# A change to a kernel

A Trainium2 kernel in raw Bass. Each change is traced through the code before it is run; then its result is given, and at the end why.

## The inputs

From the reference program:

~~~python
kernel_name = 'mk_xattn_ffn_d2_seqx_r4_4a14dd'
~~~

The reference program's inputs, by name, type and shape:

~~~text
x: float32 [8, 256, 512]
ctx_1024: float32 [8, 256, 256]
mask_BxS2_bf1: bool [8, 256]
L0_xattn_Wq: float32 [512, 2048]
L0_xattn_Wk: float32 [256, 2048]
L0_xattn_Wv: float32 [256, 2048]
L0_xattn_Wo: float32 [2048, 512]
L0_xattn_gq: float32 [128]
L0_xattn_gk: float32 [128]
L0_ffn_gate_w: float32 [2048, 512]
L0_ffn_gate_b: float32 [2048]
L0_ffn_val_w: float32 [2048, 512]
L0_ffn_val_b: float32 [2048]
L0_ffn_out_w: float32 [512, 2048]
L0_ffn_out_b: float32 [512]
L1_xattn_Wq: float32 [512, 2048]
L1_xattn_Wk: float32 [256, 1024]
L1_xattn_Wv: float32 [256, 1024]
L1_xattn_Wo: float32 [2048, 512]
L1_ffn_lut: float32 [16]
L1_ffn_gate_idx: int32 [1376, 512]
L1_ffn_up_idx: int32 [1376, 512]
L1_ffn_down_idx: int32 [512, 1376]
~~~

## The kernel

This version passes the check below. Parts that the changes do not touch are left out, as marked.

~~~python
from contextlib import ExitStack
import concourse.bass as bass
from concourse import mybir
F32, F16, BF16 = mybir.dt.float32, mybir.dt.float16, mybir.dt.bfloat16
I32, U8 = mybir.dt.int32, mybir.dt.uint8
ALU = mybir.AluOpType
ACT = mybir.ActivationFunctionType
AX = mybir.AxisListType.X
RMAX = bass.bass_isa.ReduceOp.max
RADD = bass.bass_isa.ReduceOp.add
ds = bass.ds
P = 128
T, D = 2048, 512
B, S = 8, 256
C = 256
H = 16
F0 = 2048
F1 = 1376
NT, KD, KC, ST = T // P, D // P, C // P, S // P
HG = 4
NG = H // HG
# ... lines 22 to 37 left out
class Scope(ExitStack):
    def __init__(self, nc, stage):
        super().__init__()
        self.nc, self.stage, self.sems = nc, stage, []
    def sb(self, name, shape, dt=F32):
        return self.enter_context(self.nc.sbuf_tensor(f"{self.stage}_{name}", shape, dt))
    def ps(self, name, shape, dt=F32):
        return self.enter_context(self.nc.psum_tensor(f"{self.stage}_{name}", shape, dt))
    def sem(self, name):
        self.sems.append(self.enter_context(self.nc.semaphore(f"{self.stage}_{name}")))
        return self.sems[-1]
    def zero_semaphores(self):
        self.callback(lambda: [self.nc.sync.sem_clear(sem) for sem in self.sems])
# ... lines 51 to 61 left out
class Chain:
    def __init__(self, eng, sem, start=0):
        self.eng, self.sem, self.n = eng, sem, start
    def __call__(self, ins):
        self.n += 1
        ins.then_inc(self.sem, 1)
        self.eng.wait_ge(self.sem, self.n)
# ... lines 69 to 71 left out
def load_inputs(nc, io, g):
    with Scope(nc, "load") as s:
        ctx32 = s.sb("ctx32", [P, KC, T])
        mask8 = s.sb("mask8", [P, T], U8)
        top = s.sb("top", [P, 2])
        gall = s.sb("gall", [P, 2])
        gain2 = s.sb("gain2", [P, 2])
        s_ctx, s_x, s_small = s.sem("ctx"), s.sem("x"), s.sem("small")
        s_top, s_all, s_dve, s_ident, s_hi = s.sem("top"), s.sem("all"), s.sem("dve"), s.sem("ident"), s.sem("hi")
        s_scale = s.sem("scale")
        s.zero_semaphores()
        block = s.enter_context(nc.Block())
        @block.sync
        def _(sp):
            sp.dma_start(ctx32[:, :, :], io["ctxT"].rearrange("(k p) t -> p k t", p=P)).then_inc(s_ctx, 16)
            for n in range(4):
                sp.dma_start(g.x[:, 4 * n:4 * n + 4, :],
                             io["x"].rearrange("(t p) d -> p t d", p=P)[:, 4 * n:4 * n + 4, :]).then_inc(s_x, 16)
            sp.wait_ge(s_x, 64)
        @block.scalar
        def _(act):
            act.dma_start(gain2[:, :], io["gains"]).then_inc(s_small, 16)
            act.dma_start(mask8[:, :], io["mask"].rearrange("(a n) -> a n", a=1).broadcast_to([P, T])).then_inc(s_small, 16)
            act.wait_ge(s_scale, 1)
            for k in range(KC):
                nc.scalar.activation(g.cT[:, HI, k, :], ctx32[:, k, :], ACT.Copy,
                                     scale=g.ctx_scale[:, 0:1]).then_inc(s_hi, 1)
        @block.gpsimd
        def _(pool):
            for m in (g.ident32, g.ident16):
                nc.gpsimd.memset(m[:, :], 0.0).then_inc(s_ident, 1)
            nc.gpsimd.memset(g.minus_half[:, :], -0.5)
            pool.wait_ge(s_ident, 2)
            for m in (g.ident32, g.ident16):
                nc.gpsimd.affine_select(out=m[:, :], in_=m[:, :], compare_op=ALU.not_equal, fill=1.0, base=0,
                                        pattern=[[-1, P]], channel_multiplier=1).then_inc(s_ident, 1)
            pool.wait_ge(s_top, 2)
            nc.gpsimd.partition_all_reduce(gall[:, :], top[:, :], P, RMAX).then_inc(s_all, 1)
            pool.wait_ge(s_ident, 4)
        @block.vector
        def _(dve):
            link = Chain(dve, s_dve)
            dve.wait_ge(s_small, 32)
            link(nc.vector.tensor_tensor(g.gain[:, :], gain2[:, 0:1], gain2[:, 1:2], ALU.mult))
            nc.vector.tensor_reduce(top[:, 1:2], g.gain[:, :], AX, ALU.max,
                                    apply_absolute_value=True).then_inc(s_top, 1)
            nc.vector.tensor_scalar(g.mask_add[:, :], mask8[:, :], MASKED, -MASKED, ALU.mult, ALU.add)
            link(nc.vector.tensor_reduce(g.any_valid[:, :], mask8[:, :].rearrange("p (b k) -> p b k", b=B), AX, ALU.max))
            dve.wait_ge(s_ctx, 16)
            nc.vector.tensor_reduce(top[:, 0:1], ctx32[:, :, :].rearrange("p k t -> p (k t)"), AX, ALU.max,
                                    apply_absolute_value=True).then_inc(s_top, 1)
            dve.wait_ge(s_all, 1)
            power_scales(nc.vector, link, g.ctx_scale[:, 0:2], g.ctx_inv[:, 0:2], gall[:, :])
            nc.vector.engine_nop().then_inc(s_scale, 1)
            link(nc.vector.tensor_scalar(g.gain[:, :], g.gain[:, :], g.ctx_scale[:, 1:2], 0.125, ALU.mult, ALU.mult))
            link(nc.vector.tensor_scalar(g.coef0[:, :], g.ctx_inv[:, 1:2], 8.0 / RMS_UP / float(P) ** 0.5, None, ALU.mult))
            for k in range(KC):
                dve.wait_ge(s_hi, k + 1)
                link(nc.vector.scalar_tensor_tensor(out=g.cT[:, LO, k, :], in0=ctx32[:, k, :],
                                                    scalar=g.ctx_scale[:, 0:1], in1=g.cT[:, HI, k, :],
                                                    op0=ALU.mult, op1=ALU.subtract))
def normalize_all(nc, g, xT, stage, prefetch=None, measure=None):
    G = 4
    with Scope(nc, stage) as s:
# ... lines 136 to 140 left out
        s_stats, s_aggr, s_var, s_rstd = s.sem("stats"), s.sem("aggr"), s.sem("var"), s.sem("rstd")
        s_passed = s.sem("passed")
        s_xn, s_turned, s_hi, s_lo = s.sem("xn"), s.sem("turned"), s.sem("hi"), s.sem("lo")
        s.zero_semaphores()
        block = s.enter_context(nc.Block())
        def columns(half, t):
            return xT[:, half, :, ds(t * P, P)]
        if prefetch:
            @block.sync
            def _(sp):
                prefetch(sp)
        @block.gpsimd
        def _(pool):
            for i in range(NT // G):
                pool.wait_ge(s_aggr, G * i + G)
                group = rstd[:, G * i:G * i + G]
                nc.gpsimd.tensor_scalar(group, mean_var[:, G * i:G * i + G, 1], EPS, None, ALU.add).then_inc(s_var, 1)
                pool.wait_ge(s_var, i + 1)
                nc.gpsimd.tensor_tensor(group, group, g.minus_half[:, 0:G], ALU.pow).then_inc(s_rstd, 1)
        @block.vector
        def _(dve):
# ... lines 162 to 187 left out
            for i in range(last + 1):
# ... lines 189 to 191 left out
                if i == last and measure:
                    measure(dve)
# ... lines 194 to 197 left out
        @block.tensor
        def _(pe):
            pe.sem_inc(s_turned, G)
            with pe.Fori(0, NT // G) as i:
                for n in range(G):
                    t = G * i + n
                    pe.wait_ge(s_xn, t + 1)
                    pe.wait_ge(s_lo, t + 1)
                    for k in range(KD):
                        mm = nc.tensor.transpose(bank[n][:, k, :], xn[:, n, k * P:(k + 1) * P], g.ident32[:, :])
                    mm.then_inc(s_turned, 1)
        @block.scalar
        def _(act):
            with act.Fori(0, NT // G) as i:
                for n in range(G):
                    t = G * i + n
# ... lines 214 to 220 stand in the diff
    NI = NG * B
    pieces = [KD, KC * WK // 512, KC * WK // 512, HG]
    starts = [sum(pieces[:n]) for n in range(5)]
    NP = starts[4]
# ... lines 225 to 233 stand in the diff
            wq, wk, wv, wo = io["wq"][layer], io["wk"][layer], io["wv"][layer], io["wo"][layer]
            for m, (w, width) in enumerate(((wq, HG * P), (wk, WK), (wv, WK))):
                rows = KD if m == 0 else KC
                sp.dma_start(stage[:, starts[m] * 512:starts[m + 1] * 512].rearrange("p (k c) -> p k c", k=rows),
                             w.rearrange("(k p) n -> p k n", p=P)[:, :, ds(group * width, width)]).then_inc(s_stage, 16)
            sp.dma_start(stage[:, starts[3] * 512:].rearrange("p (k c) -> p k c", k=HG),
                         wo.rearrange("(h p) n -> p h n", p=P)[:, ds(group * HG, HG), :]).then_inc(s_stage, 16)
        def look(dve, group, n):
            dve.wait_ge(s_stage, 64 * (group + 1))
            nc.vector.tensor_reduce(tops[:, ds(n, 1)], stage[:, ds(n * 512, 512)], AX, ALU.max,
                                    apply_absolute_value=True).then_inc(s_look, 1)
        normalize_all(nc, g, xT, f"l{layer}n", prefetch=lambda sp: load(sp, 0),
                      measure=lambda dve: [look(dve, 0, n) for n in range(NP)])
        s = top
        all_tops = s.sb("all_tops", [P, NP])
# ... lines 249 to 251 left out
        piece_scale = s.sb("piece_scale", [P, NP])
# ... lines 253 to 269 left out
        bias = s.sb("bias", [P, HG, ST])
# ... lines 271 to 277 left out
        s_passed = s.sem("passed")
        s_tops, s_prep, s_whi, s_wlo = (s.sem(n) for n in ("tops", "prep", "whi", "wlo"))
        s_proj, s_square, s_sum, s_var, s_root, s_rnorm, s_natural = (
            s.sem(n) for n in ("proj", "square", "sum", "var", "root", "rnorm", "natural"))
        s_turned, s_qk_hi, s_qk_lo, s_v_hi, s_v_lo = (s.sem(n) for n in ("turned", "qk_hi", "qk_lo", "v_hi", "v_lo"))
        s_score, s_masked, s_max, s_bias, s_exp, s_recip, s_recip2, s_norm = (
            s.sem(n) for n in ("score", "masked", "max", "bias", "exp", "recip", "recip2", "norm"))
        s_pt, s_pt_hi, s_pt_lo, s_att, s_att_hi, s_att_lo, s_y, s_x = (
            s.sem(n) for n in ("pt", "pt_hi", "pt_lo", "att", "att_hi", "att_lo", "y", "x"))
        s.zero_semaphores()
        block = s.enter_context(nc.Block())
        PREP = 4 + 4 + 4 + (9 if rms else 6)
        def w_piece(par, part, n, a=0, b=512):
            return W[:, ds(par, 1), part, n * 512 + a:n * 512 + b].rearrange("p a c -> p (a c)")
        def w_q(par, part, k, a=0, b=512):
            return w_piece(par, part, starts[0] + k, a, b)
        def w_kv(par, part, which, k, a=0, b=WK):
# ... lines 295 to 298 left out
        NPROJ = 6 if rms else 4
# ... lines 300 to 313 left out
        def xt(part, k, b, tt=None):
# ... lines 315 to 317 left out
        def ct(part, k, b, tt=None):
# ... lines 319 to 321 left out
        def pe_project(pe, a, b, par, n):
# ... lines 323 to 345 left out
            mm.then_inc(s_proj, 1)
# ... lines 347 to 413 left out
        def pe_body(pe, i, parB, bA, parA, new_weights=None):
# ... lines 415 to 418 left out
            if new_weights is not None:
                pe.wait_ge(s_wlo, new_weights)
# ... lines 421 to 467 left out
        def act_exp(act, i, h, parB):
            act.wait_ge(s_bias, 4 * i + h + 1)
# ... lines 470 to 472 left out
            for qt in range(ST):
                src = score_ps[h % 2][:, qt, :] if rms else masked[:, h % 2, qt, :]
                ins = nc.scalar.activation(probs[:, h % 2, qt, :], src, ACT.Exp, bias=bias[:, h, qt:qt + 1],
                                           scale=g.coef0[:, 0:1] if rms else factor[:, ds(parB, 1), 4],
                                           accum_out=rowsum[:, h, qt:qt + 1])
            ins.then_inc(s_exp, 1)
        def act_square(act, a, n):
            act.wait_ge(s_proj, 6 * a + n + 1)
            act.wait_ge(s_sum, 4 * a + n - 1)
# ... lines 482 to 501 left out
        def act_qk(act, a, n):
# ... lines 503 to 507 left out
            else:
                act.wait_ge(s_proj, 4 * a + n + 1)
# ... lines 510 to 519 left out
        def act_v(act, a, n):
            act.wait_ge(s_proj, NPROJ * a + NPROJ - NV + n + 1)
# ... lines 522 to 587 left out
        def dve_bias(dve, i, h, b, parB):
# ... lines 589 to 592 left out
            else:
                dve.wait_ge(s_exp, 4 * i + h - 1)
                nc.vector.tensor_tensor(masked[:, h % 2, :, :], score_ps[h % 2][:, :, :],
                                        g.mask_add[:, ds(b * S, S)].unsqueeze(1).broadcast_to([P, ST, S]),
                                        ALU.add).then_inc(s_masked, 1)
# ... lines 598 to 602 left out
            nc.vector.tensor_scalar(bias[:, h, :], negmax[:, h, :],
                                    g.coef0[:, 0:1] if rms else factor[:, ds(parB, 1), 4],
                                    None, ALU.mult).then_inc(s_bias, 1)
# ... lines 606 to 615 left out
        def dve_sum(dve, a, n, par):
            dve.wait_ge(s_square, 4 * a + n + 1)
            nc.vector.tensor_reduce(sums[:, n, :], square[:, n % 2, :, :], AX, ALU.add).then_inc(s_sum, 1)
            dve.wait_ge(s_sum, 4 * a + n + 1)
            nc.vector.tensor_scalar(variance[:, n, :], sums[:, n, :], factor[:, ds(par, 1), n // 2], EPS,
                                    ALU.mult, ALU.add).then_inc(s_var, 1)
# ... lines 622 to 640 left out
        def dve_qk(dve, a, n):
            dve.wait_ge(s_qk_hi, QKL * a + n + 1)
            src = turn_ps[n % 2] if rms else proj_ps[n % 2]
# ... lines 644 to 654 left out
        def dve_output(dve, i, tt, b, par):
# ... lines 656 to 658 left out
            nc.vector.scalar_tensor_tensor(out=xt_, in0=out_ps[tt][:, :], scalar=factor[:, ds(par, 1), 5],
                                           in1=xt_, op0=ALU.mult, op1=ALU.add).then_inc(s_x, 1)
# ... lines 661 to 693 left out
        def split_lo(dve, group, par, n, done):
            dve.wait_ge(s_whi, done)
            nc.vector.scalar_tensor_tensor(out=W[:, ds(par, 1), LO, ds(n * 512, 512)].rearrange("p a c -> p (a c)"),
                                           in0=stage[:, ds(n * 512, 512)], scalar=piece_scale[:, ds(n, 1)],
                                           in1=W[:, ds(par, 1), HI, ds(n * 512, 512)].rearrange("p a c -> p (a c)"),
                                           op0=ALU.mult, op1=ALU.subtract).then_inc(s_wlo, 1)
# ... lines 700 to 800 left out
        def pool_tops(pool, group):
            pool.wait_ge(s_look, NP * (group + 1))
            settle(pool, s_passed)
            nc.gpsimd.partition_all_reduce(all_tops[:, :], tops[:, :], P, RMAX).then_inc(s_tops, 1)
        primed = {"pe": ((s_proj, NPROJ), (s_turned, 4), (s_score, 4), (s_pt, 4), (s_att, 2), (s_y, 2)),
                  "act": ((s_square, 4), (s_pt_hi, 4), (s_qk_hi, QKL), (s_v_hi, NV), (s_exp, 4), (s_att_hi, 2)),
                  "dve": ((s_sum, 4), (s_var, 4), (s_rnorm, 4), (s_natural, 4), (s_qk_lo, QKL), (s_v_lo, NV),
                          (s_pt_lo, 4), (s_att_lo, 2), (s_x, 2), (s_masked, 4), (s_max, 4), (s_bias, 4),
                          (s_recip, 4), (s_recip2, 4)),
                  "pool": ((s_norm, 4), (s_root, 4))}
        def prime(eng, name):
            for sem, count in primed[name]:
                eng.sem_inc(sem, count)
        def groups(eng, body, prepare=None, extra_look=None, extra_split=None):
            with eng.Fori(0, NG - 1) as hg:
# ... lines 816 to 822 left out
            with eng.Fori(0, B - 1) as b:
                body((NG - 1) * B + b + 1, b, (NG - 1) % 2, b + 1, (NG - 1) % 2, None)
            body(NI, B - 1, (NG - 1) % 2, None, None, None)
        @block.sync
        def _(sp):
            with sp.Fori(1, NG) as group:
# ... lines 829 to 834 stand in the diff
            pe.wait_ge(s_wlo, NP)
            for n in range(NPROJ):
                pe_project(pe, 1, 0, 0, n)
            if rms:
                for n in range(4):
                    pe_turn_qk(pe, 1, n)
            pe_scores(pe, 1, 0)
            pe_scores(pe, 1, 1)
            def body(i, b, parB, bA, parA, _, hg=None):
                pe_body(pe, i, parB, bA, parA, None if hg is None else (hg + 2) * NP)
            groups(pe, body)
        @block.scalar
        def _(act):
            prime(act, "act")
            for n in range(NP):
                split_hi(act, 0, 0, n)
            if rms:
                for n in range(4):
                    act_square(act, 1, n)
                act_v(act, 1, 0)
                act_v(act, 1, 1)
            for n in range(QKL):
                act_qk(act, 1, n)
            if not rms:
                act_v(act, 1, 0)
            act_exp(act, 1, 0, 0)
            act_exp(act, 1, 1, 0)
            def body(i, b, parB, bA, parA, extra, hg=None):
                act_body(act, i, parB, bA is not None, parA, extra)
            def extra_split(group, b):
                for n in range(PER_SPLIT):
                    split_hi(act, group, group % 2, (b - LOOK) * PER_SPLIT + n)
            groups(act, body, extra_split=extra_split)
        @block.vector
        def _(dve):
# ... lines 870 to 892 left out
            def extra_split(group, b):
                for n in range(PER_SPLIT):
                    piece = (b - LOOK) * PER_SPLIT + n
                    split_lo(dve, group, group % 2, piece, group * NP + piece + 1)
            groups(dve, body, prepare=lambda group: prepare_scales(dve, group, group % 2),
                   extra_look=extra_look, extra_split=extra_split)
        @block.gpsimd
        def _(pool):
            prime(pool, "pool")
            pool_tops(pool, 0)
            if rms:
                for n in range(4):
                    pool_root(pool, 1, n)
            pool_norm(pool, 1, 0)
            pool_norm(pool, 1, 1)
# ... lines 908 to 976 stand in the diff
        rstd = s.sb("rstd", [P, 1])
        xn = s.sb("xn", [P, D])
        xi = s.sb("xi", [P, D])
        xq = s.sb("xq", [P, D], BF16)
        xqT = s.sb("xqT", [P, 2, KD, P], BF16)
        small = s.sb("small", [P, 16])
# ... lines 983 to 991 stand in the diff
        gate_ps = [s.ps(f"gate{n}", [P, 512]) for n in range(2)]
        val_ps = [s.ps(f"val{n}", [P, 512]) for n in range(2)]
        turn_ps = [s.ps(f"turn{n}", [P, 8, P], BF16) for n in range(2)]
        xturn_ps = s.ps("xturn", [P, KD, P], BF16)
        out_ps = s.ps("out", [P, D])
        (s_bias, s_stats, s_aggr, s_var, s_rstd, s_xn, s_xmax, s_xclip, s_xrec, s_xs, s_fac, s_xi, s_xq, s_xt, s_xqT,
         s_biased) = (
            s.sem(n) for n in ("bias", "stats", "aggr", "var", "rstd", "xn", "xmax", "xclip", "xrec", "xs", "fac", "xi",
                               "xq", "xt", "xqT", "biased"))
        (s_gate, s_val, s_pre, s_silu, s_v, s_hid, s_hmax, s_htop, s_hclip, s_hrec, s_hs, s_hfac, s_hi, s_hq, s_ht,
         s_hqT, s_out, s_x, s_magic) = (
            s.sem(n) for n in ("gate", "val", "pre", "silu", "v", "hid", "hmax", "htop", "hclip", "hrec", "hs", "hfac",
                               "hi", "hq", "ht", "hqT", "out", "x", "magic"))
        s_passed = s.sem("passed")
        block = s.enter_context(nc.Block())
# ... lines 1007 to 1013 stand in the diff
            return g.x[:, ds(t - 1, 1), :].rearrange("p a d -> p (a d)")
        primed = {"pe": ((s_xt, 1), (s_gate, 4), (s_val, 4), (s_ht, 2), (s_out, 1)),
                  "act": ((s_xq, 1), (s_xqT, 1), (s_silu, 4), (s_hi, 4), (s_hq, 4), (s_hqT, 2)),
                  "dve": ((s_stats, 1), (s_aggr, 1), (s_xn, 1), (s_xmax, 1), (s_xclip, 1), (s_xrec, 1), (s_xs, 1),
                          (s_fac, 2), (s_xi, 1), (s_pre, 4), (s_v, 4), (s_hmax, 4), (s_htop, 1), (s_hclip, 1),
                          (s_hrec, 1), (s_hs, 1), (s_hfac, 1), (s_x, 1)),
                  "pool": ((s_var, 1), (s_rstd, 1), (s_hid, 4), (s_biased, 1))}
        def prime(eng, name):
            for sem, count in primed[name]:
                eng.sem_inc(sem, count)
        @block.vector
        def _(dve):
# ... lines 1026 to 1039 left out
            def input_max(t):
                dve.wait_ge(s_xn, t + 1)
                dve.wait_ge(s_fac, 2 * t)
                nc.vector.tensor_reduce(small[:, 0:1], xn[:, :], AX, ALU.max,
                                        apply_absolute_value=True).then_inc(s_xmax, 1)
# ... lines 1045 to 1056 left out
            def input_round(t):
                dve.wait_ge(s_xs, t + 1)
                dve.wait_ge(s_xq, t)
                nc.vector.tensor_scalar(xi[:, :], xn[:, :], small[:, 2:3], ROUND, ALU.mult, ALU.add).then_inc(s_xi, 1)
            def fac(t, n):
                return small[:, ds(4 + 2 * (t % 2) + n, 1)]
            def pre_act(t, c):
                if c == 0:
                    dve.wait_ge(s_fac, 2 * t + 2)
# ... lines 1066 to 1078 stand in the diff
                dve.wait_ge(s_htop, t)
                nc.vector.tensor_reduce(hmax[:, c:c + 1], hid[:, c * 512:(c + 1) * 512], AX, ALU.max,
                                        apply_absolute_value=True).then_inc(s_hmax, 1)
            def hidden_scale(t):
                dve.wait_ge(s_hmax, 4 * t + 4)
                dve.wait_ge(s_hfac, t)
                nc.vector.tensor_reduce(small[:, 8:9], hmax[:, :], AX, ALU.max).then_inc(s_htop, 1)
# ... lines 1086 to 1094 left out
            def output(t):
# ... lines 1096 to 1098 left out
                nc.vector.scalar_tensor_tensor(out=x_tile(t), in0=out_ps[:, :], scalar=small[:, ds(12 + t % 2, 1)],
                                               in1=x_tile(t), op0=ALU.mult, op1=ALU.add).then_inc(s_x, 1)
            def step(k, ahead=True, behind=True):
# ... lines 1102 to 1134 left out
            dve.wait_ge(s_bias, 48)
# ... lines 1136 to 1144 left out
        def _(pool):
            def root(t):
                pool.wait_ge(s_aggr, t + 1)
                settle(pool, s_passed)
                nc.gpsimd.tensor_scalar(rstd[:, :], mean_var[:, 1:2], EPS, None, ALU.add).then_inc(s_var, 1)
# ... lines 1150 to 1157 left out
            def add_bias(t):
                pool.wait_ge(s_xn, t + 1)
                nc.gpsimd.tensor_tensor(x_tile(t), x_tile(t), obias[:, :], ALU.add).then_inc(s_biased, 1)
            def step(k, ahead=True):
# ... lines 1162 to 1171 left out
            pool.wait_ge(s_bias, 48)
# ... lines 1173 to 1178 left out
        def _(act):
            def xconvert(t):
                act.wait_ge(s_xi, t + 1)
                act.wait_ge(s_xt, t)
                nc.scalar.activation(xq[:, :], xi[:, :], ACT.Identity, bias=magic[:, 1:2]).then_inc(s_xq, 1)
# ... lines 1184 to 1194 left out
            def rounded(t, c):
# ... lines 1196 to 1198 left out
                nc.scalar.activation(hi_[:, c * 512:(c + 1) * 512], hid[:, c * 512:(c + 1) * 512], ACT.Identity,
                                     bias=magic[:, 0:1], scale=small[:, 10:11]).then_inc(s_hi, 1)
            def hconvert(t, c):
                act.wait_ge(s_hi, 4 * t + c + 1)
                act.wait_ge(s_ht, 2 * t)
                nc.scalar.activation(hq[:, c * 512:(c + 1) * 512], hi_[:, c * 512:(c + 1) * 512], ACT.Identity,
                                     bias=magic[:, 1:2]).then_inc(s_hq, 1)
            def hturn(t, n):
                act.wait_ge(s_ht, 2 * t + n + 1)
                act.wait_ge(s_out, t)
                nc.scalar.activation(hqT[:, 8 * n:8 * n + 8, :], turn_ps[n][:, :, :], ACT.Copy).then_inc(s_hqT, 1)
            def step(k, middle=True, ahead=True):
# ... lines 1211 to 1246 left out
        def _(pe):
# ... lines 1248 to 1253 left out
            def up(t, c):
                if c == 0:
                    pe.wait_ge(s_xqT, t + 1)
                for m, (bank, ready, free) in enumerate(((gate_ps, s_gate, s_pre), (val_ps, s_val, s_v))):
                    pe.wait_ge(free, 4 * t + c - 1)
                    for k in range(KD):
                        mm = nc.tensor.matmul(bank[c % 2][:, :],
                                              xqT[:, ds(t % 2, 1), k, :].rearrange("p a t -> p (a t)"),
                                              w[:, m, k * F0 + c * 512:k * F0 + (c + 1) * 512],
                                              start=k == 0, stop=k == KD - 1)
                    mm.then_inc(ready, 1)
            def hturn(t, n):
                pe.wait_ge(s_hqT, 2 * t - 1 + n)
                for j in range(8):
                    if j % 4 == 0:
                        pe.wait_ge(s_hq, 4 * t + 2 * n + j // 4 + 1)
                    mm = nc.tensor.transpose(turn_ps[n][:, j, :], hq[:, (8 * n + j) * P:(8 * n + j + 1) * P],
                                             g.ident16[:, :])
                mm.then_inc(s_ht, 1)
# ... lines 1273 to 1276 left out
                for j in range(8 * n, 8 * n + 8):
                    mm = nc.tensor.matmul(out_ps[:, :], hqT[:, j, :], w[:, 2, j * D:(j + 1) * D],
                                          start=j == 0, stop=j == NB0 - 1)
                if n == 1:
                    mm.then_inc(s_out, 1)
            def step(k, middle=True, ahead=True):
# ... lines 1283 to 1291 stand in the diff
                down(k, 1)
            prime(pe, "pe")
            xturn(1)
            for c in range(4):
                up(1, c)
            xturn(2)
            with pe.Fori(1, NT - 1) as k:
                step(k)
            step(NT - 1, ahead=False)
            step(NT, middle=False, ahead=False)
def ffn1(nc, io, g):
    NBLK = T // 512
    with Scope(nc, "f1") as s:
        gu = s.sb("gu", [P, 2, 2 * KD, F1P], F16)
        dn = s.sb("dn", [P, 2, NF, D], F16)
        xT = s.sb("xT", [P, 2, KD, T], F16)
        fac = s.sb("fac", [P, 8])
        CW = F1 // 2
        RING = 8
        GU_ROUNDS, DN_ROUNDS = 2 * KD * 2 // 4, NF // 4
        with Scope(nc, "f1w") as q:
            lut = q.sb("lut", [P, LUT])
            lut_hi16 = q.sb("lut_hi16", [P, LUT], F16)
            lut_parts = q.sb("lut_parts", [P, 2, LUT])
            diag = q.sb("diag", [P, 2, LUT, P], F16)
            lut_top = q.sb("lut_top", [P, 1])
            idx = q.sb("idx", [P, 4, CW], I32)
            idx16 = q.sb("idx16", [P, 2, 4, CW], F16)
            hot = q.sb("hot", [P, RING, CW], F16)
# ... lines 1321 to 1323 left out
            s_idx = [q.sem(f"idx{n}") for n in range(4)]
            s_lut, s_dve, s_parts, s_diag, s_i16, s_hot, s_used, s_own, s_acc = (
                q.sem(n) for n in ("lut", "dve", "parts", "diag", "i16", "hot", "used", "own", "acc"))
            s_whi, s_alo, s_ahi, s_zero, s_passed = (q.sem(n) for n in ("whi", "alo", "ahi", "zero", "passed"))
            block = q.enter_context(nc.Block())
# ... lines 1329 to 1351 left out
            def _(sp):
                def load(r, gate_up):
                    for j in (3, 0, 1, 2):
                        if gate_up:
                            src = io["gu_idxT"][ds((2 * r + j // 2) * P, P), (j % 2) * CW:(j % 2 + 1) * CW]
                        else:
# ... lines 1358 to 1360 left out
                            src = io["down_idxT"][row:row + rows_of(r, j), :]
                        if not (isinstance(r, int) and r == 0):
                            sp.wait_ge(s_i16, 4 * (r - 1) + (j + 1) % 4 + 1)
                            settle(sp, s_passed)
                        cols = cols_of(gate_up)
                        sp.dma_start(idx[0:rows_of(r, j), j, 0:cols], src).then_inc(s_idx[j], 16)
                sp.dma_start(lut[:, :], io["lut"].rearrange("(a n) -> a n", a=1).broadcast_to([P, LUT])).then_inc(s_lut, 16)
# ... lines 1368 to 1373 left out
            def _(pool):
                nc.gpsimd.memset(gu[:, :, :, F1:F1P].rearrange("p a m c -> p (a m) c"), 0.0).then_inc(s_zero, 1)
                nc.gpsimd.memset(dn[:, :, NF - 1, :], 0.0).then_inc(s_zero, 1)
                pool.sem_inc(s_alo, 2)
                pool.wait_ge(s_zero, 2)
                def own_low(r, parity, gate_up):
                    pool.wait_ge(s_ahi, r + 3)
                    settle(pool, s_passed)
                    nc.gpsimd.tensor_tensor(target(r, gate_up, LO, 3),
                                            acc[:, parity, 0:cols_of(gate_up)].rearrange("p (h c) -> p h c", h=2),
                                            target(r, gate_up, HI, 3), ALU.subtract).then_inc(s_alo, 1)
                each_round(pool, own_low)
                pool.wait_ge(s_alo, LAST + 3)
            @block.scalar
            def _(act):
                act.sem_inc(s_whi, 4)
                act.sem_inc(s_ahi, 2)
                def convert(r, parity, gate_up):
                    cols = cols_of(gate_up)
                    for j in (3, 0, 1, 2):
                        if is_last(r) and j == 2:
                            continue
                        rows = rows_of(r, j)
# ... lines 1397 to 1405 left out
                def evacuate(r, parity, gate_up):
                    half = cols_of(gate_up) // 2
                    for j in range(summed(r)):
# ... lines 1409 to 1414 left out
                        rows = rows_of(r, j)
# ... lines 1416 to 1435 left out
            def _(dve):
# ... lines 1437 to 1456 left out
                def look_up(r, parity, gate_up):
                    cols = cols_of(gate_up)
                    per_step = summed(r)
                    def mask(n):
                        j, e = n // LUT, n % LUT
                        rows = rows_of(r, j)
# ... lines 1463 to 1473 left out
                    def own_step(e):
# ... lines 1475 to 1480 left out
                        else:
                            dve.wait_ge(s_acc, LUT * r + e + 2)
                            nc.vector.scalar_tensor_tensor(out=a, in0=own_hot[:, e % 2, 0:cols], scalar=lut[:, e:e + 1],
                                                           in1=a, op0=ALU.mult, op1=ALU.add).then_inc(s_acc, 1)
# ... lines 1485 to 1494 left out
            def _(pe):
                pe.sem_inc(s_used, RING)
                pe.wait_ge(s_diag, 2 * LUT)
                def sum_up(r, parity, gate_up):
                    half = cols_of(gate_up) // 2
                    for j in range(summed(r)):
                        rows = rows_of(r, j)
                        bank = sums[(parity + j) % 2]
                        pe.wait_ge(s_whi, 2 * (3 * r + j + 1))
                        for e in range(LUT):
                            pe.wait_ge(s_hot, 3 * LUT * (r + 1) + LUT * j + e + 1)
                            for part in range(2):
                                for h in range(2):
                                    mm = nc.tensor.matmul(bank[0:rows, part, h, 0:half], diag[0:rows, part, e, 0:rows],
                                                          hot[0:rows, (LUT * j + e) % RING, h * half:(h + 1) * half],
                                                          start=e == 0, stop=e == LUT - 1)
                            mm.then_inc(s_used, 1)
                each_round(pe, sum_up)
        normalize_all(nc, g, xT, "f1n")
        silu = s.sb("silu", [P, 2, 512])
        hid = s.sb("hid", [P, 2, 512])
# ... lines 1516 to 1519 left out
        s_gate, s_up, s_silu, s_hid, s_hi, s_lo, s_out, s_x, s_store = (
            s.sem(n) for n in ("gate", "up", "silu", "hid", "hi", "lo", "out", "x", "store"))
        block = s.enter_context(nc.Block())
        @block.tensor
        def _(pe):
            def block_of(i, first=False):
                for f in range(NF):
                    for m, (bank, ready, free) in enumerate(((gate_ps, s_gate, s_silu), (up_ps, s_up, s_hid))):
                        if not (first and f < 2):
                            pe.wait_ge(free, NF * i + f - 1)
                        exact_product(pe, bank[f % 2][:, :], lambda p, k: gu[:, p, m * KD + k, f * P:(f + 1) * P],
                                      lambda p, k: xT[:, p, k, ds(i * 512, 512)], KD).then_inc(ready, 1)
                for tt in range(4):
                    if not first:
                        pe.wait_ge(s_x, 4 * i - 3 + tt)
                    for f in range(NF):
                        if tt == 0:
                            pe.wait_ge(s_lo, NF * i + f + 1)
                        mm = exact_product(pe, out_ps[tt][:, :], lambda p, k: hT[:, p, f, tt * P:(tt + 1) * P],
                                           lambda p, k: dn[:, p, f, :], 1, first=f == 0, last=f == NF - 1)
                    mm.then_inc(s_out, 1)
            block_of(0, True)
            with pe.Fori(1, NBLK) as i:
                block_of(i)
        @block.scalar
        def _(act):
            def block_of(i, first=False):
                for f in range(NF):
                    act.wait_ge(s_gate, NF * i + f + 1)
                    if not (first and f < 2):
                        act.wait_ge(s_hid, NF * i + f - 1)
                    nc.scalar.activation(silu[:, f % 2, :], gate_ps[f % 2][:, :], ACT.Silu,
                                         scale=fac[:, 2:3]).then_inc(s_silu, 1)
                    act.wait_ge(s_hid, NF * i + f + 1)
                    if not first:
                        act.wait_ge(s_out, 4 * i)
                    nc.scalar.activation(hT[:, HI, f, :], hid[:, f % 2, :], ACT.Copy).then_inc(s_hi, 1)
            block_of(0, True)
            with act.Fori(1, NBLK) as i:
                block_of(i)
        @block.vector
        def _(dve):
            def output(i):
                for tt in range(4):
                    dve.wait_ge(s_out, 4 * i + tt + 1)
                    x_tile = g.x[:, ds(4 * i + tt, 1), :].rearrange("p a d -> p (a d)")
                    nc.vector.scalar_tensor_tensor(out=x_tile, in0=out_ps[tt][:, :], scalar=fac[:, 4:5], in1=x_tile,
                                                   op0=ALU.mult, op1=ALU.add).then_inc(s_x, 1)
            def hidden(i, first=False):
                for f in range(NF):
# ... lines 1570 to 1576 left out
                    nc.vector.tensor_tensor(hT[:, LO, f, :], hid[:, f % 2, :], hT[:, HI, f, :],
# ... lines 1578 to 1583 left out
        @block.sync
        def _(sp):
            out = io["out"].rearrange("(t p) d -> p t d", p=P)
            with sp.Fori(0, NT) as t:
                sp.wait_ge(s_x, t + 1)
                sp.dma_start(out[:, ds(t, 1), :], g.x[:, ds(t, 1), :]).then_inc(s_store, 16)
            sp.wait_ge(s_store, 16 * NT)
class Shared:
    def __init__(self, s):
        self.x = s.sb("x", [P, NT, D])
        self.cT = s.sb("cT", [P, 2, KC, T], F16)
# ... lines 1595 to 1597 left out
        self.mask_add = s.sb("mask_add", [P, T])
        self.any_valid = s.sb("any_valid", [P, B])
        self.gain = s.sb("gain", [P, 1])
        self.coef0 = s.sb("coef0", [P, 1])
        self.ctx_scale = s.sb("ctx_scale", [P, 2])
        self.ctx_inv = s.sb("ctx_inv", [P, 2])
def program(nc, io):
# ... lines 1605 to 1613 stand in the diff
    import concourse.bacc as bacc
    from concourse.bass_utils import run_bass_kernel_spmd as run
    a = {k: np.asarray(v) for k, v in inputs.items()}
    arrays = {
        "x": a["x"].reshape(T, D),
        "ctxT": a["ctx_1024"].reshape(T, C).T,
        "mask": a["mask_BxS2_bf1"].reshape(T).view(np.uint8),
        "gains": np.stack([a["L0_xattn_gq"], a["L0_xattn_gk"]], axis=1),
        "gate_wT": a["L0_ffn_gate_w"].T, "val_wT": a["L0_ffn_val_w"].T, "out_wT": a["L0_ffn_out_w"].T,
        "gate_b": a["L0_ffn_gate_b"], "val_b": a["L0_ffn_val_b"], "out_b": a["L0_ffn_out_b"],
        "lut": a["L1_ffn_lut"],
        "gu_idxT": np.concatenate([a["L1_ffn_gate_idx"].T, a["L1_ffn_up_idx"].T]), "down_idxT": a["L1_ffn_down_idx"].T,
    }
    for w in ("q", "k", "v", "o"):
        for layer in range(2):
            arrays[f"w{w}{layer}"] = a[f"L{layer}_xattn_W{w}"]
    nc = bacc.Bacc("TRN2", target_bir_lowering=False, num_devices=1)
    io, feed = {}, {}
    for name, v in arrays.items():
        v = np.ascontiguousarray(v)
        feed[f"in_{name}"] = v
        io[name] = nc.dram_tensor(f"in_{name}", v.shape, mybir.dt.from_np(v.dtype), kind="ExternalInput").ap()
    for w in ("q", "k", "v", "o"):
        io[f"w{w}"] = [io[f"w{w}{layer}"] for layer in range(2)]
    io["out"] = nc.dram_tensor("out_x", (T, D), F32, kind="ExternalOutput").ap()
    program(nc, io)
    r = run(nc, [feed], core_ids=[0])
    return r.results[0]["out_x"].reshape(B, S, D)
~~~

## The check

Each version is built for the chip and then run in the instruction-level simulator with its race detector on. The run must end, and the outputs must be finite and agree with the reference within bounds. A version can fail by a data race, a semaphore race, a deadlock, NaN or inf, wrong values, a read of memory that it has not written, or a refusal by the build. The simulator fills memory that was never written with NaN and refuses most reads of bytes that still belong to an earlier tile.

## Change 1, to the kernel above

~~~diff
--- before.py
+++ after.py
@@ -214,7 +214,7 @@
                     act.wait_ge(s_turned, G + t + 1)
                     settle(act, s_passed)
                     nc.scalar.activation(columns(HI, t), bank[n][:, :, :], ACT.Copy, scale=X_UP).then_inc(s_hi, 1)
-def attention(nc, io, g, layer):
+def attention(nc, io, g, layer, xT, stage, last_loads=None):
     rms = layer == 0
     KV = HG if rms else HG // 2
     WK = KV * P
@@ -225,9 +225,7 @@
     LOOK, PER_LOOK, PER_SPLIT = (4, 3, 4) if rms else (5, 2, 5)
     AHEAD = 1 if rms else 2
     with Scope(nc, f"l{layer}x") as top:
-        xT = top.sb("xT", [P, 2, KD, T], F16)
         W = top.sb("W", [P, 2, 2, NP * 512], F16)
-        stage = top.sb("stage", [P, NP * 512])
         tops = top.sb("tops", [P, NP])
         s_stage, s_look = top.sem("stage"), top.sem("look")
         def load(sp, group):
@@ -829,6 +827,11 @@
                 sp.wait_ge(s_wlo, NP * group)
                 load(sp, group)
             sp.wait_ge(s_stage, 64 * NG)
+            if last_loads:
+                sp.wait_ge(s_wlo, NP * NG)
+                last_loads(sp, 0)
+                sp.wait_ge(s_proj, NPROJ * NI + 2)
+                last_loads(sp, 1)
         @block.tensor
         def _(pe):
             prime(pe, "pe")
@@ -908,69 +911,77 @@
             def body(i, b, parB, bA, parA, _, hg=None):
                 pool_body(pool, i, bA is not None)
             groups(pool, body, prepare=lambda group: pool_tops(pool, group))
-def ffn0(nc, io, g):
-    MATS = ("gate_wT", "val_wT", "out_wT")
+MATS = ("gate_wT", "val_wT", "out_wT")
+EARLY = (3, 4)
+def load_piece(sp, io, n, where, loaded):
+    src = io[MATS[n // 4]].rearrange("(k p) n -> p k n", p=P)
+    rows = src.shape[1] // 4
+    sp.dma_start(where.rearrange("p (a c) -> p a c", a=rows),
+                 src[:, (n % 4) * rows:(n % 4 + 1) * rows, :]).then_inc(loaded, 16)
+def ffn0(nc, io, g, early, s_load):
     with Scope(nc, "f0") as s:
         w = s.sb("w", [P, 3, KD * F0], BF16)
         gamma = s.sb("gamma", [P, 4])
         with Scope(nc, "f0w") as q:
-            raw = q.sb("raw", [P, 3, KD * F0])
+            late = q.sb("late", [P, 12 - len(early), F0])
+            raw = early + [late[:, n, :] for n in range(12 - len(early))]
             part = q.sb("part", [P, 3, 4])
             part1 = q.sb("part1", [P, 3])
             half = q.sb("half", [P, 2, 4])
-            below = q.sb("below", [P, F0], BF16)
-            s_load = [q.sem(f"load{n}") for n in range(12)]
-            s_part, s_part1, s_sum, s_dve, s_below, s_w = (
-                q.sem(n) for n in ("part", "part1", "sum", "dve", "below", "w"))
+            s_part, s_part1, s_sum, s_dve, s_half, s_below, s_pool_below, s_w = (
+                q.sem(n) for n in ("part", "part1", "sum", "dve", "half", "below", "pool_below", "w"))
             block = q.enter_context(nc.Block())
             @block.sync
             def _(sp):
-                for m, name in enumerate(MATS):
-                    for k in range(4):
-                        src = io[name].rearrange("(k p) n -> p k n", p=P)
-                        n = src.shape[1] // 4
-                        sp.dma_start(raw[:, m, k * F0:(k + 1) * F0].rearrange("p (a c) -> p a c", a=n),
-                                     src[:, k * n:(k + 1) * n, :]).then_inc(s_load[4 * m + k], 16)
+                for n in range(len(early), 12):
+                    load_piece(sp, io, n, raw[n], s_load[n])
+            @block.scalar
+            def _(act):
+                for n in range(12):
+                    act.wait_ge(s_load[n], 16)
+                    nc.scalar.activation(w[:, n // 4, n % 4 * F0:(n % 4 + 1) * F0], raw[n], ACT.Abs,
+                                         accum_out=part[:, n // 4, n % 4:n % 4 + 1]).then_inc(s_part, 1)
             @block.gpsimd
             def _(pool):
                 for m in range(3):
                     pool.wait_ge(s_part1, m + 1)
                     nc.gpsimd.partition_all_reduce(gamma[:, m:m + 1], part1[:, m:m + 1], P, RADD).then_inc(s_sum, 1)
+                    pool.wait_ge(s_half, m + 1)
+                    for k in range(2):
+                        nc.gpsimd.tensor_scalar(w[:, m, k * F0:(k + 1) * F0], raw[4 * m + k], half[:, 1, m:m + 1],
+                                                None, ALU.is_lt).then_inc(s_pool_below, 1)
             @block.vector
             def _(dve):
                 link = Chain(dve, s_dve)
                 def measure(m):
-                    for k in range(4):
-                        dve.wait_ge(s_load[4 * m + k], 16)
-                        nc.vector.tensor_reduce(part[:, m, k:k + 1], raw[:, m, k * F0:(k + 1) * F0], AX, ALU.add,
-                                                apply_absolute_value=True).then_inc(s_part, 1)
                     dve.wait_ge(s_part, 4 * m + 4)
                     nc.vector.tensor_reduce(part1[:, m:m + 1], part[:, m, :], AX, ALU.add).then_inc(s_part1, 1)
-                def quantize(m):
+                def thresholds(m):
                     dve.wait_ge(s_sum, m + 1)
                     gm = gamma[:, m:m + 1]
                     link(nc.vector.tensor_scalar(gm, gm, 1.0 / (D * F0), EPS, ALU.mult, ALU.max))
                     link(nc.vector.tensor_scalar(half[:, 0, m:m + 1], gm, 0.5, None, ALU.mult))
                     link(nc.vector.tensor_scalar(half[:, 1, m:m + 1], gm, -0.5, None, ALU.mult))
-                    for k in range(4):
+                    nc.vector.engine_nop().then_inc(s_half, 1)
+                def quantize(m):
+                    for step, k in enumerate((2, 3, 0, 1)):
                         n = 4 * m + k
-                        if n:
-                            dve.wait_ge(s_w, n)
-                        nc.vector.tensor_scalar(below[:, :], raw[:, m, k * F0:(k + 1) * F0],
-                                                half[:, 1, m:m + 1], None, ALU.is_lt).then_inc(s_below, 1)
-                        dve.wait_ge(s_below, n + 1)
-                        nc.vector.scalar_tensor_tensor(out=w[:, m, k * F0:(k + 1) * F0],
-                                                       in0=raw[:, m, k * F0:(k + 1) * F0],
-                                                       scalar=half[:, 0, m:m + 1], in1=below[:, :],
+                        mask = w[:, m, k * F0:(k + 1) * F0]
+                        if k >= 2:
+                            nc.vector.tensor_scalar(mask, raw[n], half[:, 1, m:m + 1], None, ALU.is_lt).then_inc(s_below, 1)
+                            dve.wait_ge(s_below, 2 * m + k - 1)
+                        else:
+                            dve.wait_ge(s_pool_below, 2 * m + k + 1)
+                        nc.vector.scalar_tensor_tensor(out=w[:, m, k * F0:(k + 1) * F0], in0=raw[n],
+                                                       scalar=half[:, 0, m:m + 1], in1=mask,
                                                        op0=ALU.is_gt, op1=ALU.subtract).then_inc(s_w, 1)
-                measure(0)
-                measure(1)
-                quantize(0)
-                measure(2)
-                quantize(1)
-                quantize(2)
+                for m in range(3):
+                    measure(m)
+                    thresholds(m)
+                    quantize(m)
                 dve.wait_ge(s_w, 12)
-        bias = s.sb("bias", [P, 2, F0])
+        bias = early[3:5]
+        hid, hi_ = early[5], early[6]
         obias = s.sb("obias", [P, D])
         stats = s.sb("stats", [P, 6])
         mean_var = s.sb("mean_var", [P, 2])
@@ -983,9 +994,7 @@
         pre = s.sb("pre", [P, 2, 512])
         act_gate = s.sb("act_gate", [P, 2, 512])
         val = s.sb("val", [P, 2, 512])
-        hid = s.sb("hid", [P, F0])
         hmax = s.sb("hmax", [P, 4])
-        hi_ = s.sb("hi", [P, F0])
         hq = s.sb("hq", [P, F0], BF16)
         hqT = s.sb("hqT", [P, NB0, P], BF16)
         magic = s.sb("magic", [P, 2])
@@ -1007,7 +1016,7 @@
         @block.sync
         def _(sp):
             for n, name in enumerate(("gate_b", "val_b")):
-                sp.dma_start(bias[:, n, :], io[name].rearrange("(a n) -> a n", a=1).broadcast_to([P, F0])).then_inc(s_bias, 16)
+                sp.dma_start(bias[n], io[name].rearrange("(a n) -> a n", a=1).broadcast_to([P, F0])).then_inc(s_bias, 16)
             sp.dma_start(obias[:, :], io["out_b"].rearrange("(a n) -> a n", a=1).broadcast_to([P, D])).then_inc(s_bias, 16)
             sp.wait_ge(s_bias, 48)
         def x_tile(t):
@@ -1066,13 +1075,13 @@
                 dve.wait_ge(s_gate, 4 * t + c + 1)
                 dve.wait_ge(s_silu, 4 * t + c - 1)
                 nc.vector.scalar_tensor_tensor(out=pre[:, c % 2, :], in0=gate_ps[c % 2][:, :], scalar=fac(t, 0),
-                                               in1=bias[:, 0, c * 512:(c + 1) * 512],
+                                               in1=bias[0][:, c * 512:(c + 1) * 512],
                                                op0=ALU.mult, op1=ALU.add).then_inc(s_pre, 1)
             def values(t, c):
                 dve.wait_ge(s_val, 4 * t + c + 1)
                 dve.wait_ge(s_hid, 4 * t + c - 1)
                 nc.vector.scalar_tensor_tensor(out=val[:, c % 2, :], in0=val_ps[c % 2][:, :], scalar=fac(t, 1),
-                                               in1=bias[:, 1, c * 512:(c + 1) * 512],
+                                               in1=bias[1][:, c * 512:(c + 1) * 512],
                                                op0=ALU.mult, op1=ALU.add).then_inc(s_v, 1)
             def magnitude(t, c):
                 dve.wait_ge(s_hid, 4 * t + c + 1)
@@ -1283,9 +1292,9 @@
                 for c in range(3 if middle else 0):
                     up(k + 1, c)
                 hturn(k, 0)
-                hturn(k, 1)
                 if middle:
                     up(k + 1, 3)
+                hturn(k, 1)
                 down(k, 0)
                 if ahead:
                     xturn(k + 2)
@@ -1605,9 +1614,18 @@
     with Scope(nc, "all") as s:
         g = Shared(s)
         load_inputs(nc, io, g)
-        attention(nc, io, g, 0)
-        ffn0(nc, io, g)
-        attention(nc, io, g, 1)
+        with Scope(nc, "l0") as q:
+            memory = [q.sb("stage", [P, EARLY[0] * F0]), q.sb("xT", [P, EARLY[1] * F0])]
+            early = [m[:, n * F0:(n + 1) * F0] for m, count in zip(memory, EARLY) for n in range(count)]
+            s_load = [q.sem(f"load{n}") for n in range(12)]
+            def last_loads(sp, which):
+                for n in range(EARLY[0] * which, EARLY[0] + EARLY[1] * which):
+                    load_piece(sp, io, n, early[n], s_load[n])
+            xT = memory[1][:, :].bitcast(F16).rearrange("p (a k t) -> p a k t", a=2, k=KD)
+            attention(nc, io, g, 0, xT, memory[0], last_loads)
+            ffn0(nc, io, g, early, s_load)
+        with Scope(nc, "l1") as q:
+            attention(nc, io, g, 1, q.sb("xT", [P, 2, KD, T], F16), q.sb("stage", [P, 10 * 512]))
         ffn1(nc, io, g)
 def kernel(**inputs):
     import numpy as np
~~~

### Trace

1. The diff, hunk by hunk.
- `attention` receives `xT`, `stage` and `last_loads` from its caller; its own allocations of both go.
- Its sync block gains waits on `s_wlo` and `s_proj`, each followed by DMAs into `early`.
- `ffn0`: `raw` becomes 7 `early` pieces plus 5 in `late`. ScalarE takes the Abs sums, Pool takes `is_lt` for k = 0, 1, and `below` goes. `s_half` and `s_pool_below` are new.
- `bias`, `hid` and `hi_` alias `early[3:5]`, `early[5]` and `early[6]`.
- PE `step`: `up(k + 1, 3)` moves ahead of `hturn(k, 1)`.
- `program`: scopes "l0" and "l1"; the 12 `s_load` semaphores move into "l0".

2. Shapes. Layer 0 has WK = 512, pieces [4, 2, 2, 4], NP = 12, so `stage` is 6144 = 3·2048 columns, and `starts[3] * 512:` spans 2048 = HG·512. `xT` in fp16 is 2·4·2048·2 = 32768 bytes = 4·2048·4. Layer 1 has WK = 256, pieces [4, 1, 1, 4], NP = 10, matching `10 * 512`. `last_loads(sp, 0)` covers range(0, 3), `last_loads(sp, 1)` range(3, 7). In `load_piece` a gate piece is 1 row of 2048 and an `out_wT` piece is 4 rows of 512. All agree.

3. Can pieces 0 to 2 land on `stage` while it is still read? The wait is `s_wlo >= 48`. `s_wlo` is not in `primed`, and `split_lo` adds 1 per piece, so 48 means all 12 pieces of all 4 groups are done. Each `split_lo` follows `dve.wait_ge(s_whi, done)`; for group 3, piece 11, done = 48, which covers ScalarE's reads. The `look` reads come earlier on the VectorE queue than the last `split_lo` and feed `pool_tops`. Closed by `sp.wait_ge(s_wlo, NP * NG)`.

4. Can pieces 3 to 6 land on `xT` while PE still reads it? NI = 32, NPROJ = 6, so the wait is 194. `s_proj` is primed with 6, and item a, projection n raises it to 6a + n + 1, as `act_square` waits show. Item 32 yields 193 to 198, and `body(NI, ..., None, ...)` projects no further. So 194 is reachable and means n = 0 and n = 1 of the last item are complete. `act_v` waits on 6a + 6 − NV + n + 1; with two `act_v` calls the values are n = 4, 5. `dve_sum` uses `factor[..., n // 2]`, which pairs n = 0, 1 and n = 2, 3, and `pieces` orders q before k. That places q, the only product of `xT`, at n = 0, 1. The body of `pe_project` that picks `xt` or `ct` is left out. On the printed lines the wait covers the last reader.

5. Is either new wait open to different increments? `s_wlo` has one incrementing engine. `s_proj` has PE's priming and PE's matmuls, which the Trainium skill ("TensorE: Matmul & The Clock Gate") states complete in program order. The sync engine waits for these before the block ends, so the clears of `s.zero_semaphores()` follow the waits. No ambiguity arises.

6. Do the early DMAs stay in flight past the block? Yes: no `s_load` wait stands in the attention block. Each piece has its own semaphore, incremented once by 16. They are allocated in "l0" after `load_inputs`, whose scope calls `zero_semaphores()`, so they start at 0. The targets outlive `attention`. The first reader is `act.wait_ge(s_load[n], 16)`, which closes the write-to-read order.

7. What do the `s_load` semaphores leave behind? "l0" never clears them, and they end at 16. Before the change they lived in "f0w", where the printed lines show no `zero_semaphores()` either, while layer 1 allocated afterwards. The change shifts which hardware semaphores later scopes receive. How the builder hands out freed semaphores, and whether the block resets them, is not printed. This stays an open risk and no finding.

8. Who orders reads of `raw[n]` by VectorE and Pool, now that VectorE's `s_load` waits are gone? For m = 0: ScalarE raises `s_part` to 4 after four waited loads, `measure` waits 4, Pool waits `s_part1 >= 1`, `thresholds` waits `s_sum >= 1`, Pool waits `s_half >= 1`. For m = 2 the values are 12, 3, 3, 3. Every read of pieces 4m to 4m + 3 sits behind `dve.wait_ge(s_part, 4 * m + 4)`.

9. Writes to `w`. ScalarE dumps |raw| into slice n, then Pool or VectorE overwrites it behind the same chain. ScalarE meanwhile writes matrix m + 1, a disjoint range. `s_below` waits 2m + k − 1: for m = 0 that is 1, 2; for m = 2, 5, 6. `s_pool_below` waits 2m + k + 1: 1, 2 up to 5, 6. Both match the increments, and `s_w` ends at 12. The final op reads `mask` and writes the identical slice, element for element.

10. Is `half` complete when Pool reads it? The third `link` makes VectorE wait for its completion before `engine_nop().then_inc(s_half, 1)`, so the increment follows the write. `gamma[:, m]` is written by Pool once and only then scaled. Pool's neighbours, the all-reduce and the two `is_lt` ops, touch different outputs. A cycle? Pool m needs `s_part1` m + 1; VectorE reaches `measure(m + 1)` after `s_pool_below` 2m + 2, which Pool issues before that wait. None.

11. Legality and values. All Pool operands are SBUF; the scalar is an fp32 [P, 1] pointer and the output bf16 0 or 1, exact. Whether Pool accepts `is_lt` with a pointer scalar the Trainium skill does not say. Per "ScalarE activation tables: per-element evaluation and per-set limits", the accumulator adds the fp32 results, so the bf16 output need not round the sum; per "ScalarE: Activation LUTs", abs carries a 1 ULP budget. Each column of `part` is written once. A tiny change in gamma can flip only weights at the threshold.

12. Aliases. `bias` DMAs overwrite pieces 3, 4 in the next block, after `dve.wait_ge(s_w, 12)` and the block end; readers wait `s_bias >= 48`. `hid` and `hi_` keep shape [128, 2048] fp32 and are written before `magnitude` and `hconvert` read them.

13. Space. "l0" holds 56 KiB, `w` 48 KiB, `late` 40 KiB: 144 KiB, as the earlier 48 + 96. The main part drops 32 KiB of its own tensors and keeps 56, a growth of 24 KiB: shared about 89, plus 56 + 48 + about 32, near 225? Recount: `x` 32, `cT` 16, `mask_add` 8, identities 1 gives 57. The total is about 193 KiB, under 208.

14. PE reorder. `up(k + 1, 3)` waits `s_pre`, `s_v >= 4k + 6`, produced from `up(k + 1, 1)`, already issued. A cycle needs VectorE or ScalarE to place those behind `s_ht >= 2k + 2`. Their `step` bodies are left out. The banks used are `gate_ps[1]`, `val_ps[1]` and `turn_ps[1]`, each with its wait unchanged.

15. Weighing. No printed line gives a certain fault. Possible ones, by time: the DMA over `xT`, a cycle from step 14, stale semaphores in layer 1. The riskiest new access is the DMA over `xT`, closed by `sp.wait_ge(s_proj, NPROJ * NI + 2)`. The forecast is a pass.

Verdict before the run: it passes the check (chance of passing: 66 in 100).

### Result

The version passed the check.

## Why change 1 passed

A near version was refused by the build:

~~~text
AssertionError: ran out of SBUF while allocating tensor f0_hi (dt.float32[128, 2048]); need 8192B, have 1712B (base=227632, top=229344)
  line 1658, in kernel: program(nc, io)
  line 1627, in program: ffn0(nc, io, g, early, s_load)
  line 998, in ffn0: hi_ = s.sb("hi", [P, F0])
  line 43, in sb: return self.enter_context(self.nc.sbuf_tensor(f"{self.stage}_{name}", shape, dt))
~~~

From that version to this one:

~~~diff
--- before.py
+++ after.py
@@ -981,5 +981,6 @@
                     quantize(m)
                 dve.wait_ge(s_w, 12)
-        bias = s.sb("bias", [P, 2, F0])
+        bias = early[3:5]
+        hid, hi_ = early[5], early[6]
         obias = s.sb("obias", [P, D])
         stats = s.sb("stats", [P, 6])
@@ -994,7 +995,5 @@
         act_gate = s.sb("act_gate", [P, 2, 512])
         val = s.sb("val", [P, 2, 512])
-        hid = s.sb("hid", [P, F0])
         hmax = s.sb("hmax", [P, 4])
-        hi_ = s.sb("hi", [P, F0])
         hq = s.sb("hq", [P, F0], BF16)
         hqT = s.sb("hqT", [P, NB0, P], BF16)
@@ -1018,5 +1017,5 @@
         def _(sp):
             for n, name in enumerate(("gate_b", "val_b")):
-                sp.dma_start(bias[:, n, :], io[name].rearrange("(a n) -> a n", a=1).broadcast_to([P, F0])).then_inc(s_bias, 16)
+                sp.dma_start(bias[n], io[name].rearrange("(a n) -> a n", a=1).broadcast_to([P, F0])).then_inc(s_bias, 16)
             sp.dma_start(obias[:, :], io["out_b"].rearrange("(a n) -> a n", a=1).broadcast_to([P, D])).then_inc(s_bias, 16)
             sp.wait_ge(s_bias, 48)
@@ -1077,5 +1076,5 @@
                 dve.wait_ge(s_silu, 4 * t + c - 1)
                 nc.vector.scalar_tensor_tensor(out=pre[:, c % 2, :], in0=gate_ps[c % 2][:, :], scalar=fac(t, 0),
-                                               in1=bias[:, 0, c * 512:(c + 1) * 512],
+                                               in1=bias[0][:, c * 512:(c + 1) * 512],
                                                op0=ALU.mult, op1=ALU.add).then_inc(s_pre, 1)
             def values(t, c):
@@ -1083,5 +1082,5 @@
                 dve.wait_ge(s_hid, 4 * t + c - 1)
                 nc.vector.scalar_tensor_tensor(out=val[:, c % 2, :], in0=val_ps[c % 2][:, :], scalar=fac(t, 1),
-                                               in1=bias[:, 1, c * 512:(c + 1) * 512],
+                                               in1=bias[1][:, c * 512:(c + 1) * 512],
                                                op0=ALU.mult, op1=ALU.add).then_inc(s_v, 1)
             def magnitude(t, c):
~~~

The fault that the message names is SBUF space in the main part of `ffn0`. Scope "l0" keeps `stage` and `xT` alive through the whole call: `EARLY = (3, 4)` pieces of `F0` = 2048 fp32 columns, 7·8192 = 57344 bytes per partition. The pieces of `early` have no reader once the inner block ends at `dve.wait_ge(s_w, 12)`, and the change puts four of them to use with `bias = early[3:5]` and `hid, hi_ = early[5], early[6]`.

The near version allocates these afresh: `s.sb("bias", [P, 2, F0])` takes 16384 bytes, `hid` and `hi_` 8192 each, 32768 in all, on top of the 57344. The rule comes from the message: a tensor must fit between the allocator's base and top. The build stopped at `f0_hi` with "need 8192B, have 1712B (base=227632, top=229344)". `hq`, `hqT` and `magic` were still to come. The kernel before the change holds the same three allocations; there `xT` and `stage` belonged to the scope of `attention` and were freed before `ffn0`.

The other risk, the DMA over `xT`, is held by `sp.wait_ge(s_proj, NPROJ * NI + 2)`, value 194. The race detector accepted it; a chip was not run.

The trace in hindsight. Steps 12 and 13 decided it, with step 4 for `xT`.

Step 13 is false in its total: "about 193 KiB". At `f0_hi` the near version stood at 227632 with `bias` and `hid` placed. Removing 24576 and adding `hq` 4096, `hqT` 4096 (16 blocks of 128 bf16) and `magic` 8 gives about 211256, 18088 below the top of 229344. Against the step's 208 that is about 190 KiB used. The tensors summed as "about 32" add to about 29 KiB from printed shapes. The conclusion stands.

Steps 4 and 14 rested on left-out lines; step 7 left open how the builder hands out freed semaphores, and step 11 left Pool's `is_lt` with a pointer scalar open. The pass settles all four for the build and the simulator only.

To carry over. When buffers are hoisted into an outer scope so that loads can start early, redo the per-partition SBUF sum for every later phase inside that scope, not only the phase that uses the loads. Where later tensors alias the hoisted memory, find the wait, drain or block end that orders its last read before the first new write.
